# A change to a kernel

A Trainium2 kernel in Tile for eight cores. Each change is traced through the code before it is run; then its result is given, and at the end why.

## The inputs

From the reference program:

~~~python
kernel_name = 'mk_prb_d2_jaxref_r8_cd4c79'
~~~

The reference program's inputs, by name, type and shape, before any split over the cores:

~~~text
L0_attn_x: bfloat16 [4, 512, 128]
L0_attn_Wq: bfloat16 [512, 128]
L0_attn_Wk: bfloat16 [512, 128]
L0_attn_Wv: bfloat16 [1024, 128]
L0_ffn_gate_w: bfloat16 [128, 8]
L0_ffn_gate_b: bfloat16 [8]
L0_ffn_w1: bfloat16 [8, 128, 512]
L0_ffn_b1: bfloat16 [8, 512]
L0_ffn_w2: bfloat16 [8, 512, 128]
L0_ffn_b2: bfloat16 [8, 128]
L1_attn_Wq: bfloat16 [64, 128]
L1_attn_Wk: bfloat16 [64, 128]
L1_attn_Wphi: bfloat16 [64]
L1_attn_Wy_w: bfloat16 [128, 128]
L1_attn_Wy_b: bfloat16 [128]
L1_attn_We_w: bfloat16 [128, 64]
L1_attn_We_b: bfloat16 [128]
L1_ffn_gate_w: bfloat16 [128, 8]
L1_ffn_gate_b: bfloat16 [8]
L1_ffn_w1: bfloat16 [8, 128, 256]
L1_ffn_b1: bfloat16 [8, 256]
L1_ffn_w2: bfloat16 [8, 128, 256]
L1_ffn_b2: bfloat16 [8, 256]
L1_ffn_wg: bfloat16 [8, 256, 256]
L1_ffn_bg: bfloat16 [8, 256]
L1_ffn_w3: bfloat16 [8, 256, 128]
L1_ffn_b3: bfloat16 [8, 128]
~~~

## The kernel

This version passes the check below. Parts that the changes do not touch are left out, as marked.

~~~python
from concourse import mybir, bass
from concourse.masks import make_identity, make_upper_triangular
dt = mybir.dt
A = mybir.AluOpType
F = mybir.ActivationFunctionType
X = mybir.AxisListType.X
BF = dt.bfloat16
H = dt.float16
FP = dt.float32
GROUPS = [list(range(8))]
def input_shard_spec():
    return {"L0_attn_x": (("core_a", "core_b"), None, None)}
def kernel(tc, ins, outs):
    nc = tc.nc
    out = outs[0]
    PS = bass.MemoryType.PSUM
    with (
        tc.tile_pool(name="const", bufs=1) as cp,
        tc.tile_pool(name="epool", bufs=16) as ep,
        tc.tile_pool(name="psum", bufs=8, space=PS) as pp,
        tc.tile_pool(name="work", bufs=2) as wp,
    ):
        def bank(dtype=FP):
            n = 512 if dtype == FP else 1024
            return pp.tile([128, n], dtype, name="bank", tag="bank")
        def eslot(name, dtype=BF):
            return ep.tile([128, 4096], dtype, name=name, tag="e")
        ET = mybir.EngineType
        ms = tc.manual_schedule(engines={ET.PE, ET.Activation, ET.DVE, ET.Pool, ET.SP})
        ms.__enter__()
        xs = cp.tile([128, 4, 128], BF, name="xs")
# ... lines 32 to 35 left out
        l0 = tc.alloc_tile_pool(name="l0", bufs=1)
# ... lines 37 to 44 left out
        QT = sb_[:, 0:2048].rearrange("p (t z i) -> p t z i", t=4, z=2)
        sf_ = eslot("sf_", H)
        KT = sf_[:].rearrange("p (h i) -> p h i", h=8)
# ... lines 48 to 51 left out
        S = sc_[:, 2560:3840].rearrange("p (b c) -> p b c", b=2)
# ... lines 53 to 65 left out
        gw0 = cp.tile([128, 8], BF, name="gw0")
        gw1 = cp.tile([128, 8], BF, name="gw1")
        gb0 = cp.tile([128, 8], BF, name="gb0")
        gb1 = cp.tile([128, 8], BF, name="gb1")
        nc.sync.dma_start(out=gw0[:], in_=ins["L0_ffn_gate_w"][:])
        nc.sync.dma_start(out=gb0[:], in_=ins["L0_ffn_gate_b"][:].partition_broadcast(128))
        wphi = cp.tile([128, 64], BF, name="wphi")
        nc.sync.dma_start(out=wphi[:], in_=ins["L1_attn_Wphi"][:].partition_broadcast(128))
        b1_0 = l0.tile([128, 512], BF, name="b1_0")
        b2_0 = l0.tile([80, 1024], BF, name="b2_0")
        identf = cp.tile([128, 128], FP, name="identf")
        make_identity(nc, identf[:])
        nc.gpsimd.memset(b1_0[:].bitcast(FP), 0.0)
        nc.sync.dma_start(out=b1_0[0:8, :], in_=ins["L0_ffn_b1"][:])
        nc.sync.dma_start(out=b2_0[:], in_=ins["L0_ffn_b2"][:].flatten().partition_broadcast(80))
# ... lines 81 to 84 left out
        wq1 = cp.tile([64, 128], BF, name="wq1")
        wk1 = cp.tile([64, 128], BF, name="wk1")
        wy1 = cp.tile([128, 128], BF, name="wy1")
        we1 = cp.tile([128, 64], BF, name="we1")
        yb = cp.tile([1, 2, 128], BF, name="yb")
# ... lines 90 to 92 left out
        nc.sync.dma_start(out=we1[:], in_=ins["L1_attn_We_w"][:])
        nc.sync.dma_start(out=yb[:, 0, :], in_=ins["L1_attn_Wy_b"][:].unsqueeze(0))
        nc.sync.dma_start(out=yb[:, 1, :], in_=ins["L1_attn_We_b"][:].unsqueeze(0))
        nc.sync.dma_start(out=gw1[:], in_=ins["L1_ffn_gate_w"][:])
        nc.sync.dma_start(out=gb1[:], in_=ins["L1_ffn_gate_b"][:].partition_broadcast(128))
        br = cp.tile([128, 896], BF, name="br")
        nc.gpsimd.memset(br[:].bitcast(FP), 0.0)
        nc.sync.dma_start(out=br[0:8, 0:256], in_=ins["L1_ffn_b1"][:])
        nc.sync.dma_start(out=br[0:8, 256:512], in_=ins["L1_ffn_b2"][:])
# ... lines 102 to 113 left out
        epsb = cp.tile([128, 1], FP, name="epsb")
        nc.vector.memset(epsb[:], 1e-5)
        junk = cp.tile([128, 1], FP, name="junk")
        nc.scalar.activation(junk[:], epsb[:], F.Sqrt)
        ones = cp.tile([128, 256], BF, name="ones")
        nc.vector.memset(ones[:], 1.0)
        warm = bank()
        for _ in range(18):
            nc.tensor.matmul(warm[:, 0:256], ones[:, 0:128], ones[:], start=True, stop=True)
        pid_g = nc.gpsimd.partition_id()
        h_g = pid_g % 2
        pid_v = nc.vector.partition_id()
        ident = cp.tile([128, 128], BF, name="ident")
        nc.vector.tensor_copy(out=ident[:], in_=identf[:])
        identh = cp.tile([128, 128], H, name="identh")
        nc.vector.tensor_copy(out=identh[:], in_=identf[:])
        onesf = cp.tile([128, 128], FP, name="onesf")
        nc.vector.memset(onesf[:], 1.0)
        epsr = cp.tile([64, 128], BF, name="epsr")
        nc.vector.memset(epsr[:], -1e-4)
        nc.vector.memset(QT[64:128, :, 0, :], 0.0)
        nc.vector.memset(QT[0:64, :, 1, :], 0.0)
        nc.gpsimd.memset(KTv[64:128, :, 0, :].bitcast(dt.uint32), 0x3C003C00)
        nc.gpsimd.memset(KTv[0:64, :, 1, :].bitcast(dt.uint32), 0x3C003C00)
        Va = l0.tile([128, 4, 8, 129], H, name="Va")
        nc.vector.memset(Va[:, :, :, 128:129], 1.0)
        qT = cp.tile([128, 256], BF, name="qT")
        nc.vector.memset(qT[64:128, :].bitcast(FP), 0.0)
        mask32 = cp.tile([128, 32], FP, name="mask32")
        nc.vector.tensor_reduce(out=mask32[:], in_=identf[:].rearrange("p (g k) -> p k g", g=4), axis=X, op=A.add)
        def sel(k, n, e, idn=None):
            return (ident if idn is None else idn)[0:k, e : e + 1].broadcast_to([k, n])
        def ln_stats(src, n, pool, nm):
            st = pool.tile([128, n, 6], FP, name=nm + "st")
            mv = pool.tile([128, n, 2], FP, name=nm + "mv")
            for b in range(n):
                nc.vector.bn_stats(out=st[:, b, :], in_=src(b))
            for b in range(n):
                nc.vector.bn_aggr(out=mv[:, b, :], in_=st[:, b, :])
            v = pool.tile([128, n], FP, name=nm + "v")
            nc.scalar.activation(v[:], mv[:, :, 1], F.Sqrt, bias=epsb[:])
            y = pool.tile([128, n], FP, name=nm + "y")
            nc.vector.reciprocal(out=y[:], in_=v[:])
            return mv, y
        def transposes(dst, srcs, width, eng=None, perm=0):
            idn = identh if srcs[0].dtype == H else ident
            tp = bank(srcs[0].dtype)
            for k, s in enumerate(srcs):
                nc.tensor.transpose(tp[: s.shape[1], k * width : k * width + s.shape[0]], s, idn[: s.shape[0], : s.shape[0]])
            n = len(srcs)
            src = tp[: srcs[0].shape[1], : n * width]
            if perm:
                dst = dst.rearrange("d (p t) -> d t p", t=perm)
                src = src.rearrange("d (t p) -> d t p", t=perm)
            if eng == "act":
                nc.scalar.copy(out=dst, in_=src)
            else:
                nc.vector.tensor_copy(out=dst, in_=src)
        mv0, rs0 = ln_stats(lambda b: xs[:, b, :], 4, l0, "l0")
        for b in range(4):
            nc.vector.tensor_scalar(out=xn[:, b, :], in0=xs[:, b, :], scalar1=mv0[:, b, 0:1], scalar2=rs0[:, b : b + 1], op0=A.subtract, op1=A.mult)
        transposes(wkT, [wk[:, t, :] for t in range(4)], 128, "act", 4)
        transposes(wqT, [wq[:, t, :] for t in range(4)], 128, "act", 4)
        transposes(wvT, [wv[:, t, :] for t in range(8)], 128, "act", 8)
        transposes(xnT, [xn[:, b, :] for b in range(4)], 128)
        nc.vector.tensor_copy(out=xnTo, in_=xnT[:, bass.ds((pid_v % 2) * 256, 256)])
        acc = cp.tile([128, 2, 128], FP, name="acc")
        nc.gpsimd.tensor_copy(out=acc[:], in_=xs[:, bass.ds(h_g * 2, 2), :])
        mvo = l0.tile([128, 2, 2], FP, name="mvo")
        nc.gpsimd.tensor_copy(out=mvo[:], in_=mv0[:, bass.ds(h_g * 2, 2), :])
        rso = l0.tile([128, 2], FP, name="rso")
        nc.gpsimd.tensor_copy(out=rso[:], in_=rs0[:, bass.ds(h_g * 2, 2)])
        gwf = cp.tile([128, 2, 8], FP, name="gwf")
        nc.gpsimd.tensor_copy(out=gwf[:, 0, :], in_=gw0[:])
        xnf = l0.tile([128, 2, 128], FP, name="xnf")
        for b in range(2):
            nc.gpsimd.tensor_scalar(out=xnf[:, b, :], in0=acc[:, b, :], scalar1=mvo[:, b, 0:1], scalar2=rso[:, b : b + 1], op0=A.subtract, op1=A.mult)
        nc.gpsimd.tensor_copy(out=xno, in_=xnf[:])
        u_inc = cp.tile([128, 128], BF, name="u_inc")
        make_upper_triangular(nc, u_inc[:], val=1.0, diag=True)
        win = cp.tile([1, 15], FP, name="win")
        nc.gpsimd.memset(win[:], 0.0)
        nc.gpsimd.memset(win[:, 0:7], 1.0)
        rmask = cp.tile([1, 8], FP, name="rmask")
        nc.gpsimd.tensor_copy(out=rmask[:], in_=win[:, bass.ds(7 - pid_g, 8)])
        e80 = l0.tile([128, 8], FP, name="e80")
        nc.gpsimd.iota(e80[:], pattern=[[80, 8]], base=-1, channel_multiplier=0, allow_small_or_imprecise_dtypes=True)
        u_str = cp.tile([128, 128], BF, name="u_str")
        nc.gpsimd.tensor_tensor(out=u_str[:], in0=u_inc[:], in1=ident[:], op=A.subtract)
        ind = l0.tile([128, 8, 80], BF, name="ind")
        nc.gpsimd.tensor_copy(out=ind[:], in_=ident[:, 0:8].unsqueeze(2).broadcast_to([128, 8, 80]))
        nc.gpsimd.iota(iota640, pattern=[[1, 640]], base=0, channel_multiplier=0, allow_small_or_imprecise_dtypes=True)
        ce = l0.tile([80, 8], FP, name="ce")
        nc.gpsimd.iota(ce[:], pattern=[[80, 8]], base=0, channel_multiplier=1, allow_small_or_imprecise_dtypes=True)
        dg = cp.tile([128, 64, 128], BF, name="dg")
        def build_dg(q4, w=16):
            sl = slice(q4 * w, q4 * w + w)
            nc.gpsimd.tensor_tensor(
                out=dg[:, sl, :],
                in0=ident[:].unsqueeze(1).broadcast_to([128, w, 128]),
                in1=wphi[:, sl].unsqueeze(2).broadcast_to([128, w, 128]),
                op=A.mult,
            )
        P = {}
        def k_pe(t):
            P["k", t] = bank()
            nc.tensor.matmul(P["k", t][:], wkT[:, t * 128 : t * 128 + 128], xnT, start=True, stop=True)
        def k_ev(t):
            nc.scalar.copy(out=KT[0:64, 2 * t, :], in_=P["k", t][0:64, :])
            nc.scalar.copy(out=KT[64:128, 2 * t + 1, :], in_=P["k", t][64:128, :])
        def q_pe(t2):
            ps = bank()
            P["q", t2] = ps
            for t in (2 * t2, 2 * t2 + 1):
                nc.tensor.matmul(ps[:, (t % 2) * 256 : (t % 2) * 256 + 256], wqT[:, t * 128 : t * 128 + 128], xnTo, start=True, stop=True)
        def q_ev(t2, zs=(0, 1)):
            pv = P["q", t2][:].rearrange("p (t i) -> p t i", t=2)
            for z in zs:
                nc.vector.tensor_copy(out=QT[64 * z : 64 * z + 64, 2 * t2 : 2 * t2 + 2, z, :], in_=pv[64 * z : 64 * z + 64])
        def v_pe(b, half):
            ps = bank()
            P["v", b, half] = ps
            nc.tensor.matmul(ps[:], xnT[:, b * 128 : b * 128 + 128], wvT[:, half * 512 : half * 512 + 512], start=True, stop=True)
        def v_ev(b, half, eng="act"):
            ps = P["v", b, half]
            dst, src = Va[:, b, half * 4 : half * 4 + 4, 0:128], ps[:].rearrange("p (h d) -> p h d", h=4)
            if eng == "act":
                nc.scalar.copy(out=dst, in_=src)
            else:
                nc.vector.tensor_copy(out=dst, in_=src)
        xfT0 = l0.tile([128, 256], FP, name="g0xfT")
        lg = l0.tile([128, 2, 8], FP, name="g0lg")
        def gx_pe():
            P["gx"] = bank()
            for b in range(2):
                nc.tensor.transpose(P["gx"][:, b * 128 : b * 128 + 128], xnf[:, b, :], identf[:])
        def gx_ev():
            nc.vector.tensor_copy(out=xfT0[:], in_=P["gx"][:, 0:256])
        def gl0_pe():
            P["gl"] = bank()
            for b in range(2):
                nc.tensor.matmul(P["gl"][:, b * 8 : b * 8 + 8], xfT0[:, b * 128 : b * 128 + 128], gwf[:, 0, :], start=True, stop=True)
        def gl0_ev():
            nc.vector.tensor_tensor(out=lg[:], in0=P["gl"][:, 0:16].rearrange("p (b e) -> p b e", b=2), in1=gb0[:].unsqueeze(1).broadcast_to([128, 2, 8]), op=A.add)
        def n_pe(g, k):
            h, ib = 2 * g + k // 2, k % 2
            P["n", g, k] = bank()
            nc.tensor.matmul(P["n", g, k][:], QT[:, g, h % 2, ib * 128 : ib * 128 + 128], KT[:, h, :], start=True, stop=True)
        def n_mx(g, k):
            h, ib = 2 * g + k // 2, k % 2
            nc.vector.tensor_reduce(out=mqz[:, ib, h : h + 1], in_=P["n", g, k][:], axis=X, op=A.max, negate=True)
        def m_pe(g):
            for z, r in ((0, 64), (1, 0)):
                tp = bank()
                P["m", g, z] = tp
                for ib in range(2):
                    nc.tensor.matmul(tp[r : r + 1, ib * 128 : ib * 128 + 128], mqz[:, ib, 2 * g + z : 2 * g + z + 1], identh[:], start=True, stop=True, tile_position=(0, r))
        def m_ev(g):
            nc.vector.tensor_copy(out=QT[64:65, g, 0, :], in_=P["m", g, 0][64:65, 0:256])
            nc.scalar.copy(out=QT[0:1, g, 1, :], in_=P["m", g, 1][0:1, 0:256])
        exTs = {}
        def scT(g, hs=(0, 1)):
            for hh in hs:
                h = 2 * g + hh
                exT = l0.tile([128, 4, 256], H, name="exT", tag="exT", bufs=8)
                exTs[h] = exT
                for jp in range(2):
                    ps = bank()
                    for jj in range(2):
                        jb = jp * 2 + jj
                        nc.tensor.matmul(ps[:, jj * 256 : jj * 256 + 256], KT[:, h, jb * 128 : jb * 128 + 128], QT[:, g, hh, :], start=True, stop=True)
                    nc.scalar.activation(exT[:, jp * 2 : jp * 2 + 2, :], ps[:].rearrange("p (j i) -> p j i", j=2), F.Exp)
        def av_pe(h):
            op = bank()
            P["o", h] = op
            exT = exTs.pop(h)
            for ib in range(2):
                for jb in range(4):
                    nc.tensor.matmul(op[:, ib * 129 : ib * 129 + 129], exT[:, jb, ib * 128 : ib * 128 + 128], Va[:, jb, h, :], start=jb == 0, stop=jb == 3)
        def av_ac(h):
            op = P["o", h]
            rc = l0.tile([128, 2], FP, name="rc", tag="rc", bufs=3)
            nc.vector.reciprocal(out=rc[:], in_=op[:, 0:258].rearrange("p (b d) -> p b d", b=2)[:, :, 128])
            for ib in range(2):
                nc.vector.scalar_tensor_tensor(out=acc[:, ib, :], in0=op[:, ib * 129 : ib * 129 + 128], scalar=rc[:, ib : ib + 1], in1=acc[:, ib, :], op0=A.mult, op1=A.add)
# ... lines 299 to 332 left out
        lmax = l0.tile([128, 2], FP, name="lmax")
# ... lines 334 to 338 left out
        lsh = l0.tile([128, 2, 8], FP, name="lsh")
        nc.vector.tensor_tensor(out=lsh[:], in0=lg[:], in1=lmax[:].unsqueeze(2).broadcast_to([128, 2, 8]), op=A.subtract)
        m_ev(1)
        ohf = l0.tile([128, 2, 8], BF, name="ohf")
# ... lines 343 to 354 left out
        cnt = l0.tile([1, 8], FP, name="cnt")
# ... lines 356 to 358 left out
        call = l0.tile([1, 8, 8], FP, name="call")
# ... lines 360 to 371 left out
        lex = l0.tile([128, 2, 8], FP, name="lex")
# ... lines 373 to 377 left out
        wqT1 = cp.tile([128, 64], BF, name="wqT1")
        wkT1 = cp.tile([128, 64], BF, name="wkT1")
        wyT1 = cp.tile([128, 128], BF, name="wyT1")
        weT1 = cp.tile([64, 128], BF, name="weT1")
        b1T = cp.tile([128, 2, 8], FP, name="b1T")
        tpw = bank(BF)
        wsrc = [(wq1, wqT1, 0), (wk1, wkT1, 64), (wy1, wyT1, 128), (we1, weT1, 256)]
        for w_, _, c0 in wsrc:
# ... lines 386 to 395 left out
        nc.scalar.copy(out=b1T[:], in_=tpw[:, 384:640].rearrange("p (f k) -> p f k", f=2)[:, :, 0:8])
        scT(2)
        cm = l0.tile([1, 8, 8], FP, name="cm")
        nc.vector.tensor_tensor(out=cm[:], in0=call[:], in1=rmask[:].unsqueeze(2).broadcast_to([1, 8, 8]), op=A.mult)
        n_mx(3, 1)
        pre = l0.tile([1, 8], FP, name="pre")
# ... lines 402 to 418 left out
        over = l0.tile([128, 2, 8], FP, name="over")
        idx = l0.tile([128, 2, 8], FP, name="idx")
        tt = l0.tile([128, 2], FP, name="tt")
# ... lines 422 to 456 left out
        def st_t(es, eng):
            for e in es:
                eng.tensor_scalar(out=STt[:, e, :], in0=trow, scalar1=ce[:, e : e + 1], scalar2=None, op0=A.is_equal)
# ... lines 460 to 463 left out
        def ffn1(half):
            for fb in range(4):
                ps = bank()
                nc.tensor.matmul(ps[:, 0:320], b1v[:, fb, :], ind[:].rearrange("k e c -> k (e c)")[:, half * 320 : half * 320 + 320], start=True, stop=False)
                for ee in range(4):
                    e = half * 4 + ee
                    nc.tensor.matmul(ps[:, ee * 80 : ee * 80 + 80], w1v[:, e, fb, :], xd[:, e * 80 : e * 80 + 80], start=False, stop=ee == 3)
                nc.scalar.activation(hT[:, fb, half * 320 : half * 320 + 320], ps[:, 0:320], F.Gelu_apprx_tanh)
        def ffn2(half):
            ps = bank()
            for ee in range(4):
                e = half * 4 + ee
                o = ps[0:80, ee * 128 : ee * 128 + 128]
                for fb in range(4):
                    nc.tensor.matmul(o, hT[:, fb, e * 80 : e * 80 + 80], w2v[:, e, fb, :], start=fb == 0, stop=fb == 3)
            P["y", half] = ps
        def y_ev(half):
            nc.vector.tensor_tensor(out=ye[:, half * 4 : half * 4 + 4, :], in0=P["y", half][0:80, :].rearrange("p (e d) -> p e d", e=4), in1=b2_0[:, half * 512 : half * 512 + 512].rearrange("p (e d) -> p e d", e=4), op=A.add)
        gate = l0.tile([128, 2], FP, name="gate")
# ... lines 483 to 512 left out
        for _ in range(10):
# ... lines 514 to 516 left out
        l1 = tc.alloc_tile_pool(name="l1", bufs=1)
        xf1 = cp.tile([128, 2, 128], FP, name="xf1")
        xn1 = cp.tile([128, 2, 128], BF, name="xn1")
        for b in range(2):
            nc.vector.tensor_scalar(out=xn1[:, b, :], in0=acc[:, b, :], scalar1=mv1[:, b, 0:1], scalar2=rs1[:, b : b + 1], op0=A.subtract, op1=A.mult)
        xT1 = cp.tile([128, 256], BF, name="xT1")
        transposes(xT1[:], [xn1[:, b, :] for b in range(2)], 128)
        every = wp.tile([128, 8, 256], BF, name="every", tag="ag", bufs=1)
# ... lines 525 to 528 left out
        kr0 = cp.tile([128, 64], FP, name="kr0")
        eps8 = cp.tile([128, 1], FP, name="eps8")
        nc.gpsimd.memset(eps8[:], 1e-8)
        qps = bank()
        nc.tensor.matmul(qps[0:64, 0:256], wqT1[:], xT1[:], start=True, stop=True)
        kps = bank()
        nc.tensor.matmul(kps[:, 0:64], xT1[:, 0:128], wkT1[:], start=True, stop=True)
        nc.vector.tensor_copy(out=kr0[:], in_=kps[:, 0:64])
        nc.scalar.copy(out=qT[0:64, :], in_=qps[0:64, 0:256])
        dq = nc.dram_tensor("dq", [64, 256], BF)
        nc.sync.dma_start(out=dq[:, :], in_=qT[0:64, :])
        qbc = l1.tile([128, 64, 256], BF, name="qbc")
        for a0, a1 in ((8, 16), (0, 8), (16, 32), (32, 48), (48, 64)):
            nc.sync.dma_start(out=qbc[:, a0:a1, :], in_=dq[a0:a1, :].partition_broadcast(128))
        kf = cp.tile([128, 4, 64], FP, name="kf")
        vy = cp.tile([128, 4, 129], BF, name="vy")
        nc.gpsimd.memset(vy[:, :, 128:129], 1.0)
        xTp = cp.tile([128, 256], BF, name="xTp")
        off_v = (pid_v // 2) * 512 + (1 - pid_v % 2) * 256
        KV = {}
        def kvk_pe(jb):
            src = xT1 if jb < 2 else xTp
            KV[jb] = bank()
            nc.tensor.matmul(KV[jb][:, 0:64], src[:, (jb % 2) * 128 : (jb % 2) * 128 + 128], wkT1[:], start=True, stop=True)
        def kvk(jb):
            nc.vector.tensor_scalar(out=kf[:, jb, :], in0=KV[jb][:, 0:64], scalar1=1e-8, scalar2=None, op0=A.add)
        def kvv_pe(jb):
            src = xT1 if jb < 2 else xTp
            KV[jb + 4] = bank()
            o = KV[jb + 4][:, 0:128]
            nc.tensor.matmul(o, src[:, (jb % 2) * 128 : (jb % 2) * 128 + 128], wyT1[:], start=True, stop=False)
            nc.tensor.matmul(o, ones[0:1, 0:128], yb[:, 0, :], start=False, stop=False)
            nc.tensor.matmul(o, ones[0:1, 0:128], yb[:, 1, :], start=False, stop=False)
            nc.tensor.matmul(o, epsr[:], weT1[:], start=False, stop=True)
        def kvv(jb):
            nc.vector.tensor_copy(out=vy[:, jb, 0:128], in_=KV[jb + 4][:, 0:128])
        def peer():
            nc.vector.tensor_copy(out=xTp[:], in_=every[:].rearrange("p r f -> p (r f)")[:, bass.ds(off_v, 256)])
# ... lines 567 to 570 left out
        G = {}
        def g_x():
            for b in range(2):
                nc.gpsimd.tensor_scalar(out=xf1[:, b, :], in0=acc[:, b, :], scalar1=mv1[:, b, 0:1], scalar2=rs1[:, b : b + 1], op0=A.subtract, op1=A.mult)
        xfT1 = cp.tile([128, 256], FP, name="xfT1")
        lg1 = cp.tile([128, 2, 8], FP, name="lg1")
        G["lg"] = lg1
        def gt_pe():
            G["tp"] = bank()
            for b in range(2):
                nc.tensor.transpose(G["tp"][:, b * 128 : b * 128 + 128], xf1[:, b, :], identf[:])
        def gt():
            nc.vector.tensor_copy(out=xfT1[:], in_=G["tp"][:, 0:256])
        def gl_pe():
            G["lp"] = bank()
            for b in range(2):
                nc.tensor.matmul(G["lp"][:, b * 8 : b * 8 + 8], xfT1[:, b * 128 : b * 128 + 128], gwf[:, 1, :], start=True, stop=True)
        def gl():
            nc.vector.tensor_tensor(out=lg1[:], in0=G["lp"][:, 0:16].rearrange("p (b e) -> p b e", b=2), in1=gb1[:].unsqueeze(1).broadcast_to([128, 2, 8]), op=A.add)
        top8 = cp.tile([128, 2, 8], FP, name="top8")
        p1 = cp.tile([128, 2], FP, name="p1")
        dif = cp.tile([128, 2], FP, name="dif")
        p2 = cp.tile([128, 2], FP, name="p2")
        we = cp.tile([128, 2, 8], FP, name="we")
        wm = cp.tile([128, 2, 8], FP, name="wm")
        weT = cp.tile([8, 256], BF, name="weT")
        def g_m():
            for b in range(2):
                nc.vector.max(out=top8[:, b, :], in_=G["lg"][:, b, :])
        def g_d():
            nc.vector.tensor_tensor(out=dif[:], in0=top8[:, :, 0], in1=top8[:, :, 1], op=A.subtract)
        def g_p():
            nc.vector.tensor_scalar(out=p2[:], in0=p1[:], scalar1=-0.5, scalar2=0.5, op0=A.mult, op1=A.add)
        def g_w(b):
            nc.vector.tensor_scalar(out=we[:, b, :], in0=G["lg"][:, b, :], scalar1=top8[:, b, 0:1], scalar2=p1[:, b : b + 1], op0=A.is_equal, op1=A.mult)
            nc.vector.tensor_scalar(out=wm[:, b, :], in0=G["lg"][:, b, :], scalar1=top8[:, b, 1:2], scalar2=p2[:, b : b + 1], op0=A.is_ge, op1=A.mult)
        def g_s():
            nc.vector.tensor_tensor(out=we[:], in0=we[:], in1=wm[:], op=A.add)
        def g_wt():
            tp = bank()
            for b in range(2):
                nc.tensor.transpose(tp[0:8, b * 128 : b * 128 + 128], we[:, b, :], identf[:])
            nc.vector.tensor_copy(out=weT[:], in_=tp[0:8, 0:256])
        def g_b3():
            ps = bank()
            for tb in range(2):
                nc.tensor.matmul(ps[:, tb * 128 : tb * 128 + 128], weT[:, tb * 128 : tb * 128 + 128], br[0:8, 768:896], start=True, stop=True)
            nc.vector.tensor_tensor(out=acc[:], in0=acc[:], in1=ps[:, 0:256].rearrange("p (b d) -> p b d", b=2), op=A.add)
        def a_pe(e):
            pa, pb = bank(), bank()
            G["p", e] = (pa, pb)
            for fb in range(2):
                nc.tensor.matmul(pa[:, fb * 256 : fb * 256 + 256], w1b[:, e, fb * 128 : fb * 128 + 128], xT1[:], start=True, stop=True)
            for fb in range(2):
                o = pb[:, fb * 256 : fb * 256 + 256]
                nc.tensor.matmul(o, br[:, 256 + fb * 128 : 384 + fb * 128], sel(128, 256, e), start=True, stop=False)
                nc.tensor.matmul(o, w2b[:, e, fb * 128 : fb * 128 + 128], xT1[:], start=False, stop=True)
        def a_x(e, eng="act"):
            d = ffw[:, e * 512 : e * 512 + 512]
            if eng == "act":
                nc.scalar.copy(out=d, in_=G["p", e][0][:])
            else:
                nc.vector.tensor_copy(out=d, in_=G["p", e][0][:])
        def a_z(e, fb):
            sl = slice(fb * 256, fb * 256 + 256)
            zz = ffw[:, e * 512 + fb * 256 : e * 512 + fb * 256 + 256]
            nc.vector.scalar_tensor_tensor(out=zz, in0=zz, scalar=b1T[:, fb, e : e + 1], in1=G["p", e][1][:, sl], op0=A.add, op1=A.mult)
        def b_pe(e):
            pu = bank()
            G["u", e] = pu
            z = ffw[:, e * 512 : e * 512 + 512]
            for gbk in range(2):
                o = pu[:, gbk * 256 : gbk * 256 + 256]
                nc.tensor.matmul(o, br[:, 512:768].rearrange("k (q t) -> k t q", t=2)[:, gbk, :], sel(128, 256, e), start=True, stop=False)
                for fb in range(2):
                    nc.tensor.matmul(o, wgb[:, e, fb, gbk, :], z[:, fb * 256 : fb * 256 + 256], start=False, stop=fb == 1)
        def b_act(e):
            nc.scalar.activation(ffw[:, e * 512 : e * 512 + 512], G["u", e][:], F.Silu)
        def c_pe(e):
            if e % 2 == 0:
                G["yb"] = bank()
            py = G["yb"][:, (e % 2) * 256 : (e % 2) * 256 + 256]
            G["y", e] = py
            for tb in range(2):
                for gbk in range(2):
                    nc.tensor.matmul(py[:, tb * 128 : tb * 128 + 128], ffw[:, e * 512 + gbk * 256 + tb * 128 : e * 512 + gbk * 256 + tb * 128 + 128], w3b[:, e, gbk, :], start=gbk == 0, stop=gbk == 1)
        def c_acc(e, tb):
            nc.vector.scalar_tensor_tensor(out=acc[:, tb, :], in0=G["y", e][:, tb * 128 : tb * 128 + 128], scalar=we[:, tb, e : e + 1], in1=acc[:, tb, :], op0=A.mult, op1=A.add)
        S01, S23 = bank(), bank()
        def sview(jb):
            s = S01 if jb < 2 else S23
            return s[:, (jb % 2) * 256 : (jb % 2) * 256 + 256]
        et = {}
        U = [(b, q) for q in range(4) for b in range(4)]
        NU = {v: n for n, v in enumerate(U)}
        def ev(u):
            return et[u][:].rearrange("p (a i) -> p a i", a=16)
        def y(u, share=(), fills=(), ks=range(16)):
            if u not in et:
                et[u] = eslot("et")
            jb, aq = U[u]
            fl = list(fills)
            n = 0
            for k in ks:
                a = aq * 16 + k
                p = k in share
                eng = nc.gpsimd if p else nc.vector
                eng.tensor_scalar(out=ev(u)[:, k, :], in0=qbc[:, a, :], scalar1=kf[:, jb, a : a + 1], scalar2=1e-8, op0=A.add, op1=A.max)
                if not p:
                    n += 1
                    if n % 2 == 0 and fl:
                        fl.pop(0)()
            for f in fl:
                f()
        def sq(u, k0=0, k1=16, i0=0, i1=256):
            v = ev(u)[:, k0:k1, i0:i1]
            nc.scalar.activation(v, v, F.Sqrt)
        def sc(u, k0=0, k1=16, i0=0, i1=256):
            jb, aq = U[u]
            for k in range(k0, k1):
                a = aq * 16 + k
                nc.tensor.matmul(sview(jb)[:, i0:i1], dg[:, a, :], ev(u)[:, k, i0:i1], start=(a == 0 and jb % 2 == 0), stop=a == 63, skip_group_check=True)
        SH = (4, 9, 14)
        D = 3
        L = lambda f, *a: (lambda: f(*a))
        CA = [(e, tb) for e in range(8) for tb in range(2)]
        pe_f = {
            0: [L(kvv_pe, 0), L(kvv_pe, 1), L(gt_pe)],
                3: [L(gl_pe)],
            4: [L(kvv_pe, 2), L(kvv_pe, 3), L(a_pe, 3)],
            5: [L(a_pe, 4)],
            6: [L(a_pe, 5)],
            7: [L(a_pe, 6)],
            8: [L(a_pe, 7)],
            9: [L(b_pe, e) for e in range(4)],
            10: [L(c_pe, e) for e in range(8)],
        }
        dve_f = {
            0: [L(kvv, 0), L(kvv, 1), L(gt)],
            1: [L(a_z, 0, 0), L(a_z, 0, 1)],
            2: [L(a_z, 1, 0), L(a_z, 1, 1)],
            3: [L(gl), L(g_m), L(g_d), L(a_z, 2, 0), L(a_z, 2, 1)],
            4: [L(kvv, 2), L(kvv, 3), L(a_x, 3, "dve"), L(a_z, 3, 0), L(a_z, 3, 1)],
            10: [L(g_p), L(g_w, 0), L(g_w, 1), L(g_s)] + [L(c_acc, *c) for c in CA[0:2]],
            11: [L(c_acc, *c) for c in CA[2:5]],
            12: [L(c_acc, *c) for c in CA[5:8]],
        }
        for u in range(5, 9):
            dve_f[u] = [L(a_x, u - 1, "dve"), L(a_z, u - 1, 0), L(a_z, u - 1, 1)]
        et[0] = eslot("et")
        et[1] = eslot("et")
        QB = {}
        def qb_pe(n):
            QB[n] = bank()
            for kk in range(2):
                nc.tensor.matmul(QB[n][:, kk * 256 : kk * 256 + 256], wqT1[:, 2 * n + kk : 2 * n + kk + 1].broadcast_to([128, 128]), xT1[:], start=True, stop=True)
        def y0(k, eng="dve"):
            src = QB[k // 2][:, (k % 2) * 256 : (k % 2) * 256 + 256]
            if eng == "act":
                nc.scalar.activation(ev(0)[:, k, :], src, F.Relu, bias=kr0[:, k : k + 1])
            else:
                nc.vector.tensor_scalar(out=ev(0)[:, k, :], in0=src, scalar1=kr0[:, k : k + 1], scalar2=0.0, op0=A.add, op1=A.max)
        def sq0(k0, k1):
            v = ev(0)[:, k0:k1, :]
            nc.scalar.activation(v, v, F.Sqrt, bias=eps8[:])
# ... lines 736 to 740 left out
        for k in (2, 3, 6, 7):
            y0(k, "act")
        for n in range(4, 6):
            qb_pe(n)
# ... lines 745 to 752 left out
        for k in range(12, 16):
            y0(k)
            src = QB[k // 2][:, (k % 2) * 256 : (k % 2) * 256 + 256]
            nc.vector.tensor_scalar(out=ev(1)[:, k, :], in0=src, scalar1=kf[:, 1, k : k + 1], scalar2=1e-8, op0=A.add, op1=A.max)
        a_x(0)
        sq0(12, 16)
        sq(1, 12, 16)
        a_pe(1)
        a_x(1)
        y(1, ks=range(8, 12))
        nc.vector.tensor_scalar(out=kf[:, 0, :], in0=kr0[:], scalar1=1e-8, scalar2=None, op0=A.add)
        sq(1, 8, 12)
        a_pe(2)
        a_x(2)
# ... lines 767 to 769 left out
        for jb in (2, 3):
            kvk_pe(jb)
            kvk(jb)
        y(2, SH)
        for u in range(16):
            for f in pe_f.get(u, ()):
                f()
            if u == 0:
                pass
            elif u == 1:
                sq(1, 0, 8)
            elif u < 12:
                sq(u)
            else:
                sq(u, 0, 16, 0, 128)
            if u == 9:
                for e in range(8):
                    b_act(e)
                    if e < 4:
                        b_pe(e + 4)
                nc.scalar.activation(p1[:], dif[:], F.Tanh, scale=0.5)
            if u < 12:
                sc(u)
            else:
                sc(u, 0, 16, 0, 128)
            if u + D < 16:
                y(u + D, SH, dve_f.get(u, ()))
            if u == 12:
                for c in CA[8:]:
                    c_acc(*c)
                g_wt()
            if u == 14:
                g_b3()
        fin = [cp.tile([128, 128], BF, name=f"fin{ic}") for ic in range(2)]
        EX, PO, EW = {}, {}, {}
        def ep1(ic, mid=None):
            sb = wp.tile([128, 4, 128], BF, name="sb", tag="sb")
            for jp, s in enumerate((S01, S23)):
                cp_ = nc.scalar.copy if jp and ic else nc.vector.tensor_copy
                cp_(out=sb[:, jp * 2 : jp * 2 + 2, :], in_=s[:].rearrange("p (j i) -> p j i", j=2)[:, :, ic * 128 : ic * 128 + 128])
            tp = bank(BF)
            for jb in range(4):
                nc.tensor.transpose(tp[:, jb * 128 : jb * 128 + 128], sb[:, jb, :], ident[:])
            if mid is not None:
                mid()
            nm = wp.tile([128, 1], FP, name="nm", tag="nm")
            nc.vector.tensor_reduce(out=nm[:], in_=tp[:, 0:512], axis=X, op=A.max, negate=True)
            dm = wp.tile([128, 128], BF, name="dm", tag="dm")
            nc.vector.tensor_scalar(out=dm[:], in0=ident[:], scalar1=nm[:], scalar2=None, op0=A.mult)
            return dm
        def ep2(ic, dm):
            ex = wp.tile([128, 4, 128], BF, name="ex", tag="ex")
            EX[ic] = ex
            for jb in range(4):
                nc.tensor.matmul(sview(jb)[:, ic * 128 : ic * 128 + 128], ones[:, 0:128], dm[:], start=False, stop=True, skip_group_check=True)
            for jp, s in enumerate((S01, S23)):
                nc.scalar.activation(ex[:, jp * 2 : jp * 2 + 2, :], s[:].rearrange("p (j i) -> p j i", j=2)[:, :, ic * 128 : ic * 128 + 128], F.Exp)
        def ep3(ic):
            po = bank()
            PO[ic] = po
            EW[ic] = wp.tile([128, 64], FP, name="ew", tag="ew")
            for jb in range(4):
                nc.tensor.matmul(po[:, 0:129], EX[ic][:, jb, :], vy[:, jb, :], start=jb == 0, stop=jb == 3)
        def ep4(ic, aq, late=False):
            pw = bank()
            pwv = pw[:].rearrange("p (a i) -> p a i", a=16)
            for jb in range(4):
                tv = ev(NU[jb, aq])
                for g in range(4):
                    c0 = ic * 128 + 32 * g
                    nc.tensor.matmul(pwv[32 * g : 32 * g + 32, :, :], EX[ic][:, jb, 32 * g : 32 * g + 32], tv[:, :, c0 : c0 + 32], start=jb == 0, stop=jb == 3, tile_position=(0, 32 * g))
            if late:
                return lambda: ext(ic, aq, pwv)
            return ext(ic, aq, pwv)
        def ext(ic, aq, pwv):
            tm = wp.tile([128, 16, 32], FP, name="tm", tag="tm", bufs=2)
            mk = mask32[:].unsqueeze(1).broadcast_to([128, 16, 32])
            if ic == 1 and aq == 0:
                pc = wp.tile([128, 16, 32], BF, name="pc", tag="pc", bufs=1)
                nc.scalar.copy(out=pc[:], in_=pwv)
                nc.gpsimd.tensor_tensor(out=tm[:], in0=pc[:], in1=mk, op=A.mult)
            else:
                nc.vector.tensor_tensor(out=tm[:], in0=pwv, in1=mk, op=A.mult)
            return lambda: nc.vector.tensor_reduce(out=EW[ic][:, aq * 16 : aq * 16 + 16], in_=tm[:], axis=X, op=A.add)
        outv = out[:].rearrange("n (h p b) d -> p (n h) b d", h=2, p=128)
        T = {}
        def ep5a(ic):
            tpe = bank()
            nc.tensor.transpose(tpe[0:64, 0:128], EW[ic][:], identf[:])
            ewT = wp.tile([64, 128], BF, name="ewT", tag="ewT")
            nc.vector.tensor_copy(out=ewT[:], in_=tpe[0:64, 0:128])
            T["e", ic] = ewT
        def ep5r(ic):
            rd = wp.tile([128, 1], FP, name="rd", tag="rd")
            nc.vector.tensor_scalar(out=rd[:], in0=PO[ic][:, 128:129], scalar1=1e-9, scalar2=None, op0=A.add)
            nc.vector.reciprocal(out=rd[:], in_=rd[:])
            T["r", ic] = rd
        def ep5b(ic):
            po = PO[ic]
            nc.tensor.matmul(po[:, 0:128], T["e", ic][:], weT1[:], start=False, stop=True, skip_group_check=True)
        def ep5c(ic):
            po = PO[ic]
            nc.vector.scalar_tensor_tensor(out=fin[ic][:], in0=po[:, 0:128], scalar=T["r", ic][:], in1=acc[:, ic, :], op0=A.mult, op1=A.add)
            gat = gat2[:, ic]
            with tc.collective(replica_groups=GROUPS, shared_outs=[gat], sems=1) as cc:
                (rv,) = cc.sems
                inc = cc.remote_dma_broadcast_einops(gat, fin[ic][:], remote_sem=rv, repeat="R p f -> S p R f")
                cc.wait_inc(rv, inc, acquire=[gat])
            nc.sync.dma_start(out=outv[:, :, ic, :], in_=gat)
        gat2 = wp.tile([128, 2, 8, 128], BF, name="gat", tag="ag", bufs=1)
        dm0 = ep1(0)
        for u in (12, 13):
            sq(u, 0, 16, 128, 256)
            sc(u, 0, 16, 128, 256)
        ep2(0, dm0)
        sq(14, 0, 16, 128, 256)
        ep3(0)
        ep5r(0)
        ep4(0, 0)()
        ep4(0, 1)()
        sc(14, 0, 16, 128, 256)
        sq(15, 0, 8, 128, 256)
        sq(15, 8, 16, 128, 256)
        sc(15, 0, 16, 128, 256)
        x2 = ep4(0, 2, True)
        x3 = []
        dm1 = ep1(1, lambda: x3.append(ep4(0, 3, True)))
        ep2(1, dm1)
        x2()()
        x3[0]()()
        ep3(1)
        ep5r(1)
        x0 = ep4(1, 0, True)
        ep5a(0)
        r0 = x0()
        x1 = ep4(1, 1, True)
        ep5b(0)
        ep5c(0)
        x1()()
        r0()
        ep4(1, 2)()
        ep4(1, 3)()
        ep5a(1)
        ep5b(1)
        ep5c(1)
        ms.__exit__(None, None, None)
        l1.release()
~~~

## The check

Each version is built for the chip and then run in the instruction-level simulator with its race detector on. The run must end, and the outputs must be finite and agree with the reference within bounds. A version can fail by a data race, a semaphore race, a deadlock, NaN or inf, wrong values, a read of memory that it has not written, or a refusal by the build. The simulator fills memory that was never written with NaN and refuses most reads of bytes that still belong to an earlier tile. Tile gives a tile its slot at its first write; tiles of one tag take their slots in the order in which the code first writes them, while other ready work may be reordered; a deadlock over slots is found when the kernel is built.

## Change 1, to the kernel above

~~~diff
--- before.py
+++ after.py
@@ -139,8 +139,10 @@
         nc.vector.memset(Va[:, :, :, 128:129], 1.0)
         qT = cp.tile([128, 256], BF, name="qT")
         nc.vector.memset(qT[64:128, :].bitcast(FP), 0.0)
-        mask32 = cp.tile([128, 32], FP, name="mask32")
-        nc.vector.tensor_reduce(out=mask32[:], in_=identf[:].rearrange("p (g k) -> p k g", g=4), axis=X, op=A.add)
+        mask32 = cp.tile([128, 32], BF, name="mask32")
+        maskf = cp.tile([128, 32], FP, name="maskf")
+        nc.vector.tensor_reduce(out=maskf[:], in_=identf[:].rearrange("p (g k) -> p k g", g=4), axis=X, op=A.add)
+        nc.vector.tensor_copy(out=mask32[:], in_=maskf[:])
         def sel(k, n, e, idn=None):
             return (ident if idn is None else idn)[0:k, e : e + 1].broadcast_to([k, n])
         def ln_stats(src, n, pool, nm):
@@ -664,9 +666,11 @@
         U = [(b, q) for q in range(4) for b in range(4)]
         NU = {v: n for n, v in enumerate(U)}
         def ev(u):
+            if u >= 13:
+                return qbc[:, (u - 13) * 16 : (u - 13) * 16 + 16, :]
             return et[u][:].rearrange("p (a i) -> p a i", a=16)
         def y(u, share=(), fills=(), ks=range(16)):
-            if u not in et:
+            if u not in et and u < 13:
                 et[u] = eslot("et")
             jb, aq = U[u]
             fl = list(fills)
@@ -702,8 +706,7 @@
             6: [L(a_pe, 5)],
             7: [L(a_pe, 6)],
             8: [L(a_pe, 7)],
-            9: [L(b_pe, e) for e in range(4)],
-            10: [L(c_pe, e) for e in range(8)],
+            15: [L(b_pe, e) for e in range(4)],
         }
         dve_f = {
             0: [L(kvv, 0), L(kvv, 1), L(gt)],
@@ -711,9 +714,6 @@
             2: [L(a_z, 1, 0), L(a_z, 1, 1)],
             3: [L(gl), L(g_m), L(g_d), L(a_z, 2, 0), L(a_z, 2, 1)],
             4: [L(kvv, 2), L(kvv, 3), L(a_x, 3, "dve"), L(a_z, 3, 0), L(a_z, 3, 1)],
-            10: [L(g_p), L(g_w, 0), L(g_w, 1), L(g_s)] + [L(c_acc, *c) for c in CA[0:2]],
-            11: [L(c_acc, *c) for c in CA[2:5]],
-            12: [L(c_acc, *c) for c in CA[5:8]],
         }
         for u in range(5, 9):
             dve_f[u] = [L(a_x, u - 1, "dve"), L(a_z, u - 1, 0), L(a_z, u - 1, 1)]
@@ -782,46 +782,36 @@
                 sq(u)
             else:
                 sq(u, 0, 16, 0, 128)
-            if u == 9:
-                for e in range(8):
-                    b_act(e)
-                    if e < 4:
-                        b_pe(e + 4)
-                nc.scalar.activation(p1[:], dif[:], F.Tanh, scale=0.5)
             if u < 12:
                 sc(u)
             else:
                 sc(u, 0, 16, 0, 128)
             if u + D < 16:
                 y(u + D, SH, dve_f.get(u, ()))
-            if u == 12:
-                for c in CA[8:]:
-                    c_acc(*c)
-                g_wt()
-            if u == 14:
-                g_b3()
         fin = [cp.tile([128, 128], BF, name=f"fin{ic}") for ic in range(2)]
         EX, PO, EW = {}, {}, {}
-        def ep1(ic, mid=None):
-            sb = wp.tile([128, 4, 128], BF, name="sb", tag="sb")
-            for jp, s in enumerate((S01, S23)):
-                cp_ = nc.scalar.copy if jp and ic else nc.vector.tensor_copy
-                cp_(out=sb[:, jp * 2 : jp * 2 + 2, :], in_=s[:].rearrange("p (j i) -> p j i", j=2)[:, :, ic * 128 : ic * 128 + 128])
+        SB = [wp.tile([128, 4, 128], BF, name="sb", tag="sb") for _ in range(2)]
+        TP = {}
+        nm = wp.tile([128, 4], FP, name="nm", tag="nm", bufs=1)
+        DM = [wp.tile([128, 128], BF, name="dm", tag="dm") for _ in range(2)]
+        def ep_sb(ic, j0, j1):
+            s = S01 if j0 < 2 else S23
+            nc.vector.tensor_copy(out=SB[ic][:, j0:j1, :], in_=s[:].rearrange("p (j i) -> p j i", j=2)[:, j0 % 2 : j0 % 2 + j1 - j0, ic * 128 : ic * 128 + 128])
+        def ep_tr(ic, j0, j1):
             tp = bank(BF)
+            TP[ic, j0] = tp
+            for jb in range(j0, j1):
+                nc.tensor.transpose(tp[:, (jb - j0) * 128 : (jb - j0) * 128 + 128], SB[ic][:, jb, :], ident[:])
+        def ep_mx(ic, j0, j1, c):
+            nc.vector.tensor_reduce(out=nm[:, c : c + 1], in_=TP[ic, j0][:, 0 : (j1 - j0) * 128], axis=X, op=A.max, negate=True)
+        def ep_dm(ic, c):
+            nc.vector.tensor_scalar(out=DM[ic][:], in0=ident[:], scalar1=nm[:, c : c + 1], scalar2=None, op0=A.mult)
+        def ep_sub(ic):
             for jb in range(4):
-                nc.tensor.transpose(tp[:, jb * 128 : jb * 128 + 128], sb[:, jb, :], ident[:])
-            if mid is not None:
-                mid()
-            nm = wp.tile([128, 1], FP, name="nm", tag="nm")
-            nc.vector.tensor_reduce(out=nm[:], in_=tp[:, 0:512], axis=X, op=A.max, negate=True)
-            dm = wp.tile([128, 128], BF, name="dm", tag="dm")
-            nc.vector.tensor_scalar(out=dm[:], in0=ident[:], scalar1=nm[:], scalar2=None, op0=A.mult)
-            return dm
-        def ep2(ic, dm):
+                nc.tensor.matmul(sview(jb)[:, ic * 128 : ic * 128 + 128], ones[:, 0:128], DM[ic][:], start=False, stop=True, skip_group_check=True)
+        def ep_exp(ic):
             ex = wp.tile([128, 4, 128], BF, name="ex", tag="ex")
             EX[ic] = ex
-            for jb in range(4):
-                nc.tensor.matmul(sview(jb)[:, ic * 128 : ic * 128 + 128], ones[:, 0:128], dm[:], start=False, stop=True, skip_group_check=True)
             for jp, s in enumerate((S01, S23)):
                 nc.scalar.activation(ex[:, jp * 2 : jp * 2 + 2, :], s[:].rearrange("p (j i) -> p j i", j=2)[:, :, ic * 128 : ic * 128 + 128], F.Exp)
         def ep3(ic):
@@ -830,7 +820,7 @@
             EW[ic] = wp.tile([128, 64], FP, name="ew", tag="ew")
             for jb in range(4):
                 nc.tensor.matmul(po[:, 0:129], EX[ic][:, jb, :], vy[:, jb, :], start=jb == 0, stop=jb == 3)
-        def ep4(ic, aq, late=False):
+        def ew_pe(ic, aq):
             pw = bank()
             pwv = pw[:].rearrange("p (a i) -> p a i", a=16)
             for jb in range(4):
@@ -838,18 +828,16 @@
                 for g in range(4):
                     c0 = ic * 128 + 32 * g
                     nc.tensor.matmul(pwv[32 * g : 32 * g + 32, :, :], EX[ic][:, jb, 32 * g : 32 * g + 32], tv[:, :, c0 : c0 + 32], start=jb == 0, stop=jb == 3, tile_position=(0, 32 * g))
-            if late:
-                return lambda: ext(ic, aq, pwv)
-            return ext(ic, aq, pwv)
-        def ext(ic, aq, pwv):
-            tm = wp.tile([128, 16, 32], FP, name="tm", tag="tm", bufs=2)
-            mk = mask32[:].unsqueeze(1).broadcast_to([128, 16, 32])
-            if ic == 1 and aq == 0:
-                pc = wp.tile([128, 16, 32], BF, name="pc", tag="pc", bufs=1)
+            return pwv
+        mk = mask32[:].unsqueeze(1).broadcast_to([128, 16, 32])
+        def ext(ic, aq, pwv, how="dve"):
+            tm = wp.tile([128, 16, 32], BF, name="tm", tag="tm", bufs=3)
+            if how == "dve":
+                nc.vector.tensor_tensor(out=tm[:], in0=pwv, in1=mk, op=A.mult)
+            else:
+                pc = wp.tile([128, 16, 32], BF, name="pc", tag="pc", bufs=2)
                 nc.scalar.copy(out=pc[:], in_=pwv)
-                nc.gpsimd.tensor_tensor(out=tm[:], in0=pc[:], in1=mk, op=A.mult)
-            else:
-                nc.vector.tensor_tensor(out=tm[:], in0=pwv, in1=mk, op=A.mult)
+                (nc.gpsimd if how == "pool" else nc.vector).tensor_tensor(out=tm[:], in0=pc[:], in1=mk, op=A.mult)
             return lambda: nc.vector.tensor_reduce(out=EW[ic][:, aq * 16 : aq * 16 + 16], in_=tm[:], axis=X, op=A.add)
         outv = out[:].rearrange("n (h p b) d -> p (n h) b d", h=2, p=128)
         T = {}
@@ -877,38 +865,95 @@
                 cc.wait_inc(rv, inc, acquire=[gat])
             nc.sync.dma_start(out=outv[:, :, ic, :], in_=gat)
         gat2 = wp.tile([128, 2, 8, 128], BF, name="gat", tag="ag", bufs=1)
-        dm0 = ep1(0)
-        for u in (12, 13):
+        b_act(0)
+        nc.scalar.activation(p1[:], dif[:], F.Tanh, scale=0.5)
+        ep_sb(0, 0, 2)
+        g_p()
+        for b in range(2):
+            g_w(b)
+        g_s()
+        ep_sb(0, 2, 4)
+        ep_tr(0, 0, 4)
+        ep_mx(0, 0, 4, 0)
+        ep_dm(0, 0)
+        b_act(1)
+        b_pe(4)
+        b_act(2)
+        b_pe(5)
+        b_act(3)
+        g_wt()
+        b_pe(6)
+        b_act(4)
+        ep_sub(0)
+        b_pe(7)
+        c_pe(0)
+        c_pe(1)
+        for c in CA[0:4]:
+            c_acc(*c)
+        b_act(5)
+        b_act(6)
+        g_b3()
+        c_pe(2)
+        c_pe(3)
+        for c in CA[4:8]:
+            c_acc(*c)
+        b_act(7)
+        ep_sb(1, 0, 2)
+        ep_exp(0)
+        c_pe(4)
+        c_pe(5)
+        for c in CA[8:12]:
+            c_acc(*c)
+        sq(12, 0, 16, 128, 256)
+        c_pe(6)
+        c_pe(7)
+        for c in CA[12:16]:
+            c_acc(*c)
+        for u in (13, 14):
             sq(u, 0, 16, 128, 256)
-            sc(u, 0, 16, 128, 256)
-        ep2(0, dm0)
-        sq(14, 0, 16, 128, 256)
+        sq(15, 0, 8, 128, 256)
+        sq(15, 8, 16, 128, 256)
         ep3(0)
         ep5r(0)
-        ep4(0, 0)()
-        ep4(0, 1)()
+        w = ew_pe(0, 0)
+        ext(0, 0, w)()
+        w = ew_pe(0, 1)
+        ext(0, 1, w)()
+        sc(12, 0, 16, 128, 256)
+        w2 = ew_pe(0, 2)
+        ep_sb(1, 2, 3)
+        ep_tr(1, 0, 3)
+        ep_mx(1, 0, 3, 1)
+        ext(0, 2, w2)()
+        sc(13, 0, 16, 128, 256)
+        w3 = ew_pe(0, 3)
+        ext(0, 3, w3)()
         sc(14, 0, 16, 128, 256)
-        sq(15, 0, 8, 128, 256)
-        sq(15, 8, 16, 128, 256)
+        ep5a(0)
+        ep5b(0)
+        ep5c(0)
+        nc.scalar.activation(junk[:], epsb[:], F.Exp)
         sc(15, 0, 16, 128, 256)
-        x2 = ep4(0, 2, True)
-        x3 = []
-        dm1 = ep1(1, lambda: x3.append(ep4(0, 3, True)))
-        ep2(1, dm1)
-        x2()()
-        x3[0]()()
+        ep_sb(1, 3, 4)
+        ep_tr(1, 3, 4)
+        ep_mx(1, 3, 4, 2)
+        nc.vector.tensor_tensor(out=nm[:, 3:4], in0=nm[:, 1:2], in1=nm[:, 2:3], op=A.min)
+        ep_dm(1, 3)
+        ep_sub(1)
+        ep_exp(1)
         ep3(1)
         ep5r(1)
-        x0 = ep4(1, 0, True)
-        ep5a(0)
-        r0 = x0()
-        x1 = ep4(1, 1, True)
-        ep5b(0)
-        ep5c(0)
-        x1()()
-        r0()
-        ep4(1, 2)()
-        ep4(1, 3)()
+        w0 = ew_pe(1, 0)
+        t0 = ext(1, 0, w0, "act")
+        w1 = ew_pe(1, 1)
+        t0()
+        t1 = ext(1, 1, w1, "act")
+        w2 = ew_pe(1, 2)
+        t1()
+        t2 = ext(1, 2, w2, "act")
+        w3 = ew_pe(1, 3)
+        t2()
+        ext(1, 3, w3)()
         ep5a(1)
         ep5b(1)
         ep5c(1)
~~~

### Trace

1. The diff, in order.
 - `mask32` becomes BF, fed from a new FP `maskf` by `tensor_copy`.
 - `ev(u)` for u >= 13 returns 16 rows of `qbc`; `y` no longer makes an `et` slot (tag "e", 16 slots) for 13, 14, 15.
 - `pe_f`/`dve_f`: `b_pe(0..3)` move from trip 9 to 15; `c_pe`, `g_p`, `g_w`, `g_s` and `c_acc` leave the loop, as do `b_act`, Tanh, `g_wt` and `g_b3`.
 - `ep1`/`ep2` split into `ep_sb`, `ep_tr`, `ep_mx`, `ep_dm`, `ep_sub`, `ep_exp`; `nm` is one [128,4] tile, `SB` and `DM` two tiles each.
 - `ep4` becomes `ew_pe`; `ext` gets BF `tm` (3 bufs) and BF `pc` (2 bufs).
 - The tail is reordered, with a dummy `F.Exp` into `junk`.

2. Mask. `maskf` is written by `tensor_reduce` before the copy reads it. Entries are 0 and 1, exact in BF. `mk` is built after `mask32`. In `ext`, each partition keeps one nonzero of 32 columns per a, so the reduce over `tm` into FP `EW` adds one BF value to zeros. `ewT` is BF anyway, so the rounding lost is of a size already present. One tensor input of the multiply is in PSUM, the other in SBUF, which is within the VectorE limit of one PSUM tensor. In the "act" form both are in SBUF. "pool" is never passed.

3. Does `ev(13..15)` overwrite `qbc` rows still needed? U[13]=(1,3), U[14]=(2,3), U[15]=(3,3), all with aq=3, so they read rows 48..63. They write rows 0..15, 16..31, 32..47. Rows 0..15 are read only by units with aq=0 (u 0..3); `y(3)` is emitted in trip 0, `y(13)` in trip 10. Rows 16..31 serve u 4..7, last `y(7)` in trip 4; `y(14)` is in trip 11. Rows 32..47 serve u 8..11, last `y(11)` in trip 8; `y(15)` is in trip 12. Both VectorE and GpSimd (SH = 4, 9, 14) read and write, but these are accesses of one tile in code order, so dependencies are tracked. Rows 48..63 are never overwritten. Shape [128,16,256] BF equals the `et` view. Closed by `(u - 13) * 16`.

4. Slots of tag "e". `ffw`, `wgb` and `w3b` now live to the tail; `et[0..12]` live to `ew_pe(1, ...)`. If the weights occupy one slot for `wgb` and one for `w3b`, that is 13+3 = 16, exactly the pool. `w1b` and `w2b` are last read by `a_pe(7)` in trip 8, before `y(11)` in that trip. The lines that place these weights are left out. In the old code `et[12]` was first written in trip 9, ahead of `c_pe` in trip 10, with `ffw` and `w3b` still live; a wait there on trip 10 cannot be excluded, but nothing printed shows a seventeenth tile.

5. Order of FFN data. `b_act(e)` overwrites the z that `b_pe(e)` reads: `b_pe(0..3)` sit in trip 15, `b_pe(4)` precedes `b_act(4)`, and 5, 6, 7 likewise. `c_pe(e)` needs `b_act(e)`: `c_pe(0)`, `c_pe(1)` follow `b_act(4)`; `c_pe(2)`, `c_pe(3)` follow `b_act(6)`; `c_pe(4..7)` follow `b_act(7)`. `CA[0:4]` is e=0,1; `CA[4:8]` e=2,3; `CA[8:12]` e=4,5; `CA[12:16]` e=6,7: all sixteen once. `we` is made by `g_w`, `g_s` after Tanh writes `p1`; `dif` comes from trip 3. `g_wt` and `g_b3` follow `g_s`. `acc` is complete before `ep5c(0)`.

6. Banks, 8 in all. `S01`, `S23` take 2, `u0..u3` 4, `TP[0,0]` 1, `u4` 1: eight. `u5` needs `b_act(0)` or `ep_mx(0...)`, both emitted earlier. `g_wt`'s bank, `u6`, `u7` need later frees, by `b_act(1)`, `b_act(2)`, `b_act(3)`, all emitted before and dependent only on earlier matmuls. Does VectorE stall matter? `g_p` waits for Tanh, which waits for `b_act(0)`, which waits for `b_pe(0)`: no cycle. `ep_sub(0)` waits for `ep_dm(0, 0)`, earlier on VectorE. Each `yb` bank is freed by its four `c_acc`. Late: `S01`, `S23`, `PO[0]`, `w2`, `TP[1,0]`, `w3` make 6; then `S01`, `S23` until `ep_exp(1)`, `PO[1]`, `w0..w3`. Every reader precedes the next need. No cycle.

7. `ep_sb(1, 0, 2)` is emitted before `sc(12, 0, 16, 128, 256)` and `sc(13, ...)`. U[12]=(0,3) and U[13]=(1,3) add 16 more a values to exactly those S01 columns. So `SB[1]` blocks 0 and 1 hold sums of 48 of 64 a values. `ep_sb(1, 2, 3)` precedes `sc(14, ...)`, so block 2 is partial too; block 3 follows `sc(15, ...)`. Does this give wrong values? `SB` feeds only `ep_tr` and then `ep_mx`, hence the shift. `ep_sub(1)` adds the shift to the PSUM scores in `sview(jb)`, after all `sc`. Numerator `EX` and denominator `PO[...,128]` carry the same factor, so it cancels. Only overflow, or a denominator near the added 1e-9, would show it. The shift errs by at most a sum of 16 wphi times sqrt terms; exp would need an excess near 88 to overflow. The printed lines give no magnitudes of that order. For ic=0 all four blocks are complete.

8. Is the mid-accumulation read legal? The Trainium skill's PSUM page says hardware allows a synchronised read of a partial sum in the middle of a group. The S01 accesses by PE, VectorE and ScalarE fall in one bank, which the scheduler serializes. Those columns were written by `sc(0)` onward, so their bits are set, and the later `sc` with start=False accumulates. The matmuls carry `skip_group_check=True`. A builder check on stop flags at a read is not visible.

9. Combining the maxima: `nm` columns hold -max; `A.min` of columns 1 and 2 gives minus the larger maximum. Column 1 is written by `ep_mx(1, 0, 3, 1)` over 384 columns, which `ep_tr(1, 0, 3)` filled; column 2 by `ep_mx(1, 3, 4, 2)` over 128. `SB[1]` indices: `j0 % 2` gives 0:2, 0:1, 1:2 — right for S01, S23, S23. All read parts are written first.

10. Tail data. `sq(12..15, ..., 128, 256)` precede their `sc`; `ew_pe(0, aq)` reads columns 0..127, already through Sqrt. `ew_pe(1, aq)` follows all Sqrt of the second half. `t0`, `t1`, `t2` run before `ep5a(1)`; for ic=0 the four reduces run before `ep5a(0)`. At most two `tm` are held, with 3 slots. `junk` is written and read by nobody; its input `epsb` is initialised. Tanh, Silu, Exp, Sqrt were already used.

11. Collective: `ep5c(0)` keeps its body and comes before `ep5c(1)`; `gat2` is made once before, as earlier, with `every` last read by `peer`. Nothing of its semaphores changes. Space: `tm` falls from 4 to 3 KiB, `pc` rises by 1 KiB; growth is a few dozen bytes.

12. Weighing: no certain fault. The riskiest new access is the partial-score read of step 7, closed by `ep_sub(1)` acting on the full scores with a shift that cancels. The `qbc` reuse closes by trip numbers. Left over are the slot count of step 4 and any check of step 8. Expected: it passes.

Verdict before the run: it passes the check (chance of passing: 79 in 100).

### Result

The version passed the check.

## Why change 1 passed

A near version deadlocked:

~~~text
concourse.bass_interp.DeadlockException: Deadlock detected!
Tile et_1467 (needed by I-1472, InstTensorScalarPtr from kernel.py::680) is waiting for a slot of tag 'e' of pool 'epool' (bufs=16); all of that tag's slots are held by et_1044, et_1081, et_1117, et_1156, et_1214, et_1261, et_1306, et_1351, et_1396, et_1433, et_895, et_896, et_998, f3_166, ffw_167, fg_165.
If the tiles on a line above must be live at the same time, raise bufs= for their tag or give some of them another tag.
Core 0, ins I-1469, InstTensorScalarPtr from kernel.py::680 deadlocked waiting for instruction I-1468, InstTensorScalarPtr from kernel.py::680 to start in instruction I-1469
[cut]
~~~

From that version to this one:

~~~diff
--- before.py
+++ after.py
@@ -664,10 +664,12 @@
             return s[:, (jb % 2) * 256 : (jb % 2) * 256 + 256]
         et = {}
-        U = [(b, 0) for b in range(4)] + [(b, q) for b in range(4) for q in range(1, 4)]
+        U = [(b, q) for q in range(4) for b in range(4)]
         NU = {v: n for n, v in enumerate(U)}
         def ev(u):
+            if u >= 13:
+                return qbc[:, (u - 13) * 16 : (u - 13) * 16 + 16, :]
             return et[u][:].rearrange("p (a i) -> p a i", a=16)
         def y(u, share=(), fills=(), ks=range(16)):
-            if u not in et:
+            if u not in et and u < 13:
                 et[u] = eslot("et")
             jb, aq = U[u]
~~~

The place most likely to break is the slot budget of tag "e" (`bufs=16`). The FFN work moved behind the loop, so `ffw` and the late weights stay live while `y` still makes `et` tiles. The near version's message lists sixteen holders: thirteen `et_` tiles plus `f3_166`, `ffw_167`, `fg_165`. `et_1467`, the fourteenth, waits for a slot that the last readers `ew_pe`, `b_pe` and `c_pe` would have to free, and these come later in the code.

The changed lines in `y` and `ev` cure it. `if u not in et and u < 13:` stops the count at thirteen `et` tiles, so 13 + 3 = 16 fits. `return qbc[:, (u - 13) * 16 : (u - 13) * 16 + 16, :]` gives units 13 to 15 rows 0 to 47 of `qbc` instead.

That reuse is safe in this version's order, `U = [(b, q) for q in range(4) for b in range(4)]`. Units 12 to 15 all read rows 48 to 63, and rows 0 to 47 are last read by `y(3)`, `y(7)` and `y(11)`, before `y(13)`. In the near version's order units 13 to 15 are (3,1), (3,2), (3,3); by the code the rows that they would overwrite have their last readers in units 3, 13 and 14, each earlier than the write, so the new order is not what cures the deadlock (not run).

On a chip. No chip run of this version is shown, and a pass in the simulator leaves that open.

The trace in hindsight. Step 4 decided it, with step 3 for the reuse. Step 4's 13 + 3 = 16 is right, with `ffw`, `wgb` and `w3b` as the three; the message names `f3_166`, `ffw_167`, `fg_165`. That each takes one slot rested on left-out lines, and the message settles it. Step 6's "make 6" lists six banks correctly, yet "Every reader precedes the next need" was asserted without a full count; the pass settles it. Step 6 also asks for one free too many: `u5` and the bank of `g_wt` can take the two freed by `b_act(0)` and `ep_mx(0, 0, 4, 0)`, so `u6` and `u7` do not need `b_act(3)`. Step 11's "growth is a few dozen bytes" holds: `mask32` and `maskf` together add 64 bytes per partition, and `SB` and `DM` already had two slots each. `tm` at 3 KiB and `pc` at 2 KiB are right. The pass also settles step 8's doubt about a builder check, and step 7's unquantified shift for the test inputs.

To carry over. When work is moved behind a loop, count the tiles of each shared tag that now stay live across it; where a unit is redirected into an older buffer, check from the unit order that the rows it overwrites have had their last reader.
